# A change to a kernel

A Trainium2 kernel in Tile. Each change is traced through the code before it is run; then its result is given, and at the end why.

## The inputs

From the reference program:

~~~python
kernel_name = 'mk_adj_seq_d2_adj_256_c2c99b'
~~~

The reference program's inputs, by name, type and shape:

~~~text
x: float32 [128, 128, 256]
adj: int32 [128, 128, 128]
L0_gnn_Wq: float32 [256, 256]
L0_gnn_bq: float32 [256]
L0_gnn_Wk: float32 [256, 256]
L0_gnn_bk: float32 [256]
L0_gnn_Wv: float32 [4, 256, 256]
L0_gnn_bv: float32 [4, 256]
L0_gnn_Wo: float32 [256, 256]
L0_gnn_bo: float32 [256]
L0_gnn_W1: float32 [256, 1024]
L0_gnn_b1: float32 [1024]
L0_gnn_W2: float32 [1024, 256]
L0_gnn_b2: float32 [256]
L0_gnn_g1: float32 [256]
L0_gnn_beta1: float32 [256]
L0_gnn_g2: float32 [256]
L0_gnn_beta2: float32 [256]
L1_gnn_W1: float32 [256, 256]
L1_gnn_a1: float32 [512, 1]
L1_gnn_W2: float32 [256, 256]
L1_gnn_a2: float32 [512, 1]
L1_gnn_w_ff1: float32 [256, 1024]
L1_gnn_b_ff1: float32 [1024]
L1_gnn_w_ff2: float32 [1024, 256]
L1_gnn_b_ff2: float32 [256]
L1_gnn_g_ln1: float32 [256]
L1_gnn_b_ln1: float32 [256]
L1_gnn_g_ln2: float32 [256]
L1_gnn_b_ln2: float32 [256]
~~~

## The kernel

This version passes the check below. Parts that the changes do not touch are left out, as marked.

~~~python
import math
from contextlib import ExitStack
import concourse.bass as bass
import concourse.tile as tile
from concourse import mybir
from concourse.masks import make_identity
from concourse._compat import with_exitstack
F32 = mybir.dt.float32
I32 = mybir.dt.int32
AF = mybir.ActivationFunctionType
ALU = mybir.AluOpType
AX = mybir.AxisListType
PSUM = bass.MemoryType.PSUM
# ... lines 14 to 17 left out
P = 128
G = 4
T = G * P
H = 8
class Weights:
    def __init__(self, tc, const, a):
        self.tc, self.nc, self.const, self.a = tc, tc.nc, const, a
        self.queue = tc.nc.scalar
    def tile(self, shape, name, dtype=F32):
        return self.const.tile(shape, dtype, tag=name, name=name)
    def w(self, name, t=None):
        w = self.a[name]
        if t is None:
            t = self.tile([P, w.shape[0] // P, w.shape[1]], "w_" + name)
        self.nc.sync.dma_start(t, w.rearrange("(c p) n -> p c n", p=P))
        return t
    def col(self, name):
        v = self.a[name]
        t = self.tile([P, v.shape[0] // P], "c_" + name)
        with self.nc.allow_non_contiguous_dma(reason="a bias vector as columns"):
            self.queue.dma_start(t, v.rearrange("(c p) -> p c", p=P))
        return t
    def row(self, name, first=None, t=None):
        v = self.a[name]
        n = 1
        for s in v.shape:
            n *= s
        n = first or n
        if t is None:
            t = self.tile([P, n], "r_" + name)
        self.queue.dma_start(
            t, bass.AP(tensor=v.tensor, offset=v.offset, ap=[[0, P], [1, n]])
        )
        return t
    def row_sum(self, n1, n2, t=None):
        r1, r2 = self.row(n1), self.row(n2, t=t)
        self.nc.gpsimd.tensor_add(r1, r1, r2)
        return r1
    def constants(self):
        nc = self.nc
        self.ident = self.tile([P, P], "ident")
        make_identity(nc, self.ident)
        self.ones = self.tile([P, P // 4], "ones")
        nc.vector.memset(self.ones, 1.0)
        self.eps = self.tile([P, 1], "eps")
        nc.vector.memset(self.eps, EPS)
        self.lo = self.tile([P, 1], "lo")
        nc.vector.memset(self.lo, LO)
        self.none = self.tile([1, 1], "none")
        self.mhalf = self.tile([P, G], "mhalf")
        nc.vector.memset(self.mhalf, -0.5)
    def columns(self, wt, arow, scr, name):
        nch, d = wt.shape[1], wt.shape[2]
        wa = self.tile([P, nch, 2], "wa_" + name)
        for c in range(nch):
            for s in range(2):
                self.nc.vector.scalar_tensor_tensor(
                    scr, wt[:, c, :], 1.0, arow[:, s * d : (s + 1) * d],
# ... lines 76 to 78 left out
def over(r, n=G):
    return r[:, None, :].to_broadcast([P, n, r.shape[1]])
def flat(t):
    return t.rearrange("p b d -> p (b d)")
def fast_pass(ctx, tc, a, out):
    nc = tc.nc
    x, xT, adjT = a["x"], a["xT"], a["adjT"]
    TOK, D = x.shape
    NG = TOK // T
    NCH = D // P
    DH = D // H
    HC = P // DH
    FF = a["L0_gnn_W1"].shape[1]
    NF = FF // P
    SCALE = 1.0 / math.sqrt(DH)
    const = ctx.enter_context(tc.tile_pool(name="const", bufs=1))
    io = ctx.enter_context(tc.tile_pool(name="io", bufs=4))
    w2p = ctx.enter_context(tc.tile_pool(name="work", bufs=2))
    w3p = ctx.enter_context(tc.tile_pool(name="work3", bufs=3))
    w1p = ctx.enter_context(tc.tile_pool(name="work1", bufs=1))
# ... lines 99 to 105 stand in the diff
        xt = (w2p if g == 1 else w1p).tile(
            [P, NCH, T], F32, tag="yT" if g == 1 else "xT", name=f"xT_{g}"
        )
        nc.sync.dma_start(
            xt, xT[:, g * T : (g + 1) * T].rearrange("(c p) t -> p c t", p=P)
        )
        return xt
    def load_rest(g):
        ad = w3p.tile([P, G, P], I32, tag="adj", name=f"adj_{g}")
        nc.sync.dma_start(ad, adjT[:, g * G : (g + 1) * G, :])
        xr = io.tile([P, G, D], F32, tag="x", name=f"x_{g}")
        nc.sync.dma_start(
            xr, x[g * T : (g + 1) * T, :].rearrange("(b p) d -> p b d", p=P)
        )
        return ad, xr
    def entered(g):
# ... lines 122 to 143 stand in the diff
        n = math.prod(shape)
# ... lines 145 to 165 stand in the diff
    g1r = k.row("L0_gnn_g1")
    be1b2 = k.row_sum("L0_gnn_beta1", "L0_gnn_b2", cut(D))
    second = entered(1)
    w2 = forms("L0_gnn_W2")
    NU = D + 4
    gw = flat(w1p.tile([P, G, NU], F32, tag="wh", name="gw"))[:, : 2 * NCH * D].rearrange(
        "p (i c n) -> p i c n", i=2, c=NCH
    )
    ga = flat(w1p.tile([P, G, D + 2], F32, tag="yh", name="ga"))[:, : 4 * D].rearrange(
        "p (i n) -> p i n", i=2
    )
    for i in range(2):
        k.w(f"L1_gnn_W{i + 1}", gw[:, i])
        k.row(f"L1_gnn_a{i + 1}", t=ga[:, i])
    g2c, be2c = k.col("L0_gnn_g2"), k.col("L0_gnn_beta2")
    g2r, be2r = k.row("L0_gnn_g2"), k.row("L0_gnn_beta2")
    u1, c1 = forms("L1_gnn_w_ff1"), k.col("L1_gnn_b_ff1")
    u2 = forms("L1_gnn_w_ff2")
    h1c, he1c = k.col("L1_gnn_g_ln1"), k.col("L1_gnn_b_ln1")
    h1r = k.row("L1_gnn_g_ln1")
    he1c2 = k.row_sum("L1_gnn_b_ln1", "L1_gnn_b_ff2", cut(D))
    h2r, he2r = k.row("L1_gnn_g_ln2"), k.row("L1_gnn_b_ln2")
    def mm_tile(name):
        return ps_s.tile([P, T], F32, tag="s", name=name)
    wu = k.tile([P, NCH, NU], "wu")
    def graph_weights():
        scr = small2.tile([P, 2, P], F32, tag="x22", name="gscr")
        wa1 = k.columns(gw[:, 0], ga[:, 0], flat(scr), "1")
# ... lines 194 to 200 stand in the diff
            pt = mm_tile(f"pgt_{m}")
            for c in range(NCH):
                nc.tensor.transpose(
                    pt[:, c * P : (c + 1) * P], gw[:, 0, c, m * P : (m + 1) * P], k.ident
                )
            nc.scalar.copy(gw1T[:, m, :], pt[:, :D])
        yield
        for m in range(NCH):
            pu = mm_tile(f"pgw_{m}")
            for cols, rhs in ((slice(0, D), gw[:, 1]), (slice(D, D + 2), wa2)):
                for c in range(NCH):
                    nc.tensor.matmul(
                        pu[:, cols], gw1T[:, c, m * P : (m + 1) * P], rhs[:, c, :],
                        start=(c == 0), stop=(c == NCH - 1),
                    )
            nc.scalar.copy(wu[:, m, : D + 2], pu[:, : D + 2])
        nc.vector.tensor_copy(wu[:, :, D + 2 :], wa1)
        yield
    c_adj = k.tile([P, NG], "c_adj")
    c_att = k.tile([P, 2, NG, 2], "c_att")
    c_gat = k.tile([P, NG, 2, G], "c_gat")
    c_out = k.tile([P, NG, G, 2], "c_out")
    seeded = ps_1.tile([P, T], F32, tag="fb", name="seeded")
    def transposed(y, gc, bc, n):
        yT = w2p.tile([P, NCH, T], F32, tag="yT", name="yT_" + n)
        for c in range(NCH):
            pt = ps_s.tile([P, T], F32, tag="s", name=f"pt_{n}_{c}")
# ... lines 228 to 231 left out
            nc.scalar.activation(
                yT[:, c, :], pt, AF.Identity, bias=bc[:, c : c + 1], scale=gc[:, c : c + 1]
# ... lines 234 to 237 left out
    def variances(S, i, bs):
        if ("mv", i) not in S:
            S["mv", i] = (
                c_out[:, S["g"]] if i == 3
                else small.tile([P, G, 2], F32, tag="mv", name=f"mv_{i}_{S['g']}")
            )
        st = small.tile([P, 2, 6], F32, tag="st", name=f"st_{i}_{S['g']}_{bs.start}")
        for b in range(bs.start, bs.stop):
            nc.vector.bn_stats(st[:, b % 2, :], S["x"][:, b, :])
        for b in range(bs.start, bs.stop):
            nc.vector.bn_aggr(S["mv", i][:, b, :], st[:, b % 2, :])
    def added(S, i, p, po):
        x = flat(S["x"][:, pair(p), :])
        nc.vector.tensor_add(x, po, x)
        variances(S, i, pair(p))
    def root(S, i, bs=slice(0, G)):
        n = f"{i}_{S['g']}_{bs.start}"
# ... lines 255 to 257 left out
    def normed(S, i, bs=slice(0, G)):
        x, mv, rs = S["x"], S["mv", i], S["rs", i]
        scalar = i < 3 or bs.stop - bs.start < G
        if scalar:
            sh = small.tile([P, G], F32, tag="sh", name=f"sh_{i}_{S['g']}_{bs.start}")
# ... lines 263 to 265 left out
        for b in range(bs.start, bs.stop):
            if scalar:
                nc.scalar.activation(
                    x[:, b, :], x[:, b, :], AF.Identity, bias=sh[:, b : b + 1],
# ... lines 270 to 278 left out
    def scaled(S, i, step, ps=range(G // 2)):
        for p in ps:
            x = S["x"][:, pair(p)]
            op = (nc.vector.tensor_mul, nc.vector.tensor_add)[step]
            op(x, x, over(rows[i][step], 2))
    def norm(S, i):
        root(S, i)
        yield
        normed(S, i)
        yield
        for step in range(2):
            scaled(S, i, step)
            yield
    TH = T // 2
    def turned(S, i):
        n = f"{i}_{S['g']}"
        S["xT", i + 1] = yT = transposed(S["x"], *cols[i], n)
        if i == 1:
            return
        S["yS", i + 1] = ys = w1p.tile([P, 4, TH], F32, tag="yS", name="yS_" + n)
        a11, a21, a12, a22 = (yT[:, c, h * TH : (h + 1) * TH] for c in range(2) for h in range(2))
        nc.vector.tensor_sub(ys[:, 2], a11, a21)
        nc.vector.tensor_add(ys[:, 0], a21, a22)
        nc.vector.tensor_sub(ys[:, 1], a22, ys[:, 2])
        nc.vector.tensor_sub(ys[:, 3], a12, ys[:, 1])
    def ffn(S, i, wa, ba, func, wb_):
        n = f"{i}_{S['g']}"
        yT, ys, x = S["xT", i], S["yS", i], S["x"]
        a11, _, a12, a22 = (yT[:, c, h * TH : (h + 1) * TH] for c in range(2) for h in range(2))
        s1, s2, s3, s4 = (ys[:, m] for m in range(4))
# ... lines 309 to 312 left out
        def product(bank, form, m, r, start=False):
            for s in range(2):
                f = 2 * r + s
                nc.tensor.matmul(
                    bank[:, s * TH : (s + 1) * TH], wa[:, form, 0, f * P : (f + 1) * P], m,
                    start=start and s == 0, stop=True, skip_group_check=True,
                )
        def product2(bank, form, m, start=False):
            for s in range(2):
                for f in range(NF // 2):
                    nc.tensor.matmul(
                        bank[:, s * P : (s + 1) * P], m[:, f, s * P : (s + 1) * P],
                        wb_[:, form, f, :], start=start and s + f == 0, stop=True,
                        skip_group_check=True,
                    )
        def hidden(k2, h, r=None):
            f0, f1 = (0, NF // 2) if r is None else (2 * r, 2 * r + 2)
            return hT[:, k2 * NF // 2 + f0 : k2 * NF // 2 + f1, h * TH : (h + 1) * TH]
        def activated(src, r, k2, h):
            o = hidden(k2, h, r)
            for s in range(2):
                f = k2 * NF // 2 + 2 * r + s
                nc.scalar.activation(
                    o[:, s], o[:, s] if src is None else src[:, s * TH : (s + 1) * TH], func,
                    bias=ba[:, f : f + 1],
# ... lines 338 to 340 left out
        def begun(r):
            pa = ps_1.tile([P, T], F32, tag="fa", name=f"ph1_{n}_{r}")
            product(pa, B11, a11, r, True)
            return pa
        pa = begun(0)
        nc.scalar.copy(seeded, pa)
        yield
        for r in range(RN):
            rs = slice(2 * r, 2 * r + 2)
            pe = ps_1.tile([P, T], F32, tag="fe", name=f"ph7_{n}_{r}")
            product(pe, T3, s3, r, True)
            p7 = w1p.tile([P, T], F32, tag="p7", name=f"p7_{n}_{r}")
            nc.scalar.copy(p7, pe)
            yield
            product(seeded, T2, s2, r)
            p16 = w1p.tile([P, T], F32, tag="p16", name=f"p16_{n}_{r}")
            nc.scalar.copy(p16, seeded)
            yield
            product(pa, B21, a12, r)
            activated(pa, r, 0, 0)
            yield
            product(seeded, T1, s1, r)
            nc.vector.tensor_add(hidden(1, 1, r), halves(seeded), halves(p7))
            activated(None, r, 1, 1)
            yield
            product(pe, T4, a22, r)
            nc.vector.tensor_add(hidden(0, 1, r), halves(pe), halves(p16))
# ... lines 368 to 372 left out
            product(seeded, B22, s4, r)
# ... lines 374 to 377 left out
            if r + 1 < RN:
                nc.scalar.copy(seeded, pa)
            yield
        def quarter(q, k2):
            return x[:, pair(q), k2 * P : (k2 + 1) * P]
        def bank(t):
            return t[:, : 2 * P].rearrange("p (b d) -> p b d", b=2)
        def part(name):
            return small2.tile([P, 2, P], F32, tag=name, name=f"{name}_{n}")
        pa = ps_1.tile([P, T], F32, tag="fa", name=f"po1_{n}")
        product2(pa, B11, hidden(0, 0), True)
        nc.scalar.copy(seeded[:, : 2 * P], pa[:, : 2 * P])
        yield
        pe = ps_1.tile([P, T], F32, tag="fe", name=f"po7_{n}")
        product2(pe, T3, h3, True)
        x22 = part("x22")
        nc.vector.tensor_add(x22, bank(pe), quarter(1, 1))
        yield
        product2(seeded, T2, h2)
        x21 = part("x21")
        nc.vector.tensor_add(x21, bank(seeded), quarter(1, 0))
        yield
        product2(pa, B21, hidden(1, 0))
        nc.vector.tensor_add(quarter(0, 0), bank(pa), quarter(0, 0))
        yield
        product2(seeded, T1, hidden(0, 1))
        nc.vector.tensor_add(quarter(1, 1), bank(seeded), x22)
# ... lines 405 to 408 left out
        product2(pe, T4, hidden(1, 1))
        nc.vector.tensor_add(quarter(1, 0), bank(pe), x21)
        variances(S, i, pair(1))
        yield
        product2(seeded, B22, hidden(1, 0))
        nc.vector.tensor_add(quarter(0, 1), bank(seeded), quarter(0, 1))
# ... lines 415 to 417 left out
    def first_ffn(S):
        yield from ffn(S, 1, w1, b1, AF.Gelu, w2)
    def second_ffn(S):
        yield from ffn(S, 3, u1, c1, AF.Relu, u2)
    def table(func):
        nc.scalar.activation(k.none, k.eps[:1], func)
    gelu, exp = lambda: table(AF.Gelu), lambda: table(AF.Exp)
    def in_order(*steps):
        for s in steps:
            if callable(s):
                s()
                continue
            gen, n = s if isinstance(s, tuple) else (s, 1)
            for _ in range(n):
                next(gen, None)
    def prepared(S):
# ... lines 434 to 471 stand in the diff
                for s in range(HC):
                    rs = slice(s * DH, (s + 1) * DH)
                    nc.tensor.matmul(
                        pss[s][:, u, c, :], kT[rs, c, bs], qT[rs, c, bs],
                        start=True, stop=True,
                    )
# ... lines 478 to 483 stand in the diff
        )
        for s in range(HC):
            nc.vector.tensor_mul(
                pm[:, s], S["e", p][:, s],
                S["ad"][:, pair(p), None, :].to_broadcast([P, 2, NCH, P]),
            )
    def sums(S, p):
        e, pm = S["e", p], S["pm", p]
# ... lines 492 to 503 stand in the diff
                        d0 = r * D + c * P + s * DH
                        nc.tensor.matmul(
                            pav[s * DH : (s + 1) * DH, u, c, :],
# ... lines 507 to 512 stand in the diff
            rd, pden, AF.Identity, accum_out=c_att[:, 1, g, p : p + 1]
        )
        nc.scalar.activation(
            pden, pden, AF.Relu, bias=k.lo, scale=-1.0, accum_out=c_att[:, 0, g, p : p + 1]
        )
        yield
        nc.vector.reciprocal(rd[:, 0], rd[:, 0])
        yield
        nc.vector.reciprocal(rd[:, 1], rd[:, 1])
        for u in range(2):
            bs = slice((2 * p + u) * P, (2 * p + u + 1) * P)
            nc.vector.tensor_mul(oT[:, :, bs], pav[:, u], rd[:, u])
        yield
# ... lines 526 to 538 stand in the diff
                for c in range(NCH):
                    nc.tensor.matmul(
                        po[:, s * D : (s + 1) * D], oT[:, c, b * P : (b + 1) * P], wo[:, c, :],
# ... lines 542 to 547 stand in the diff
        if direct:
            for b in range(G):
                nc.tensor.matmul(
                    pr[:, b * P : (b + 1) * P], columns[:, b : b + 1].to_broadcast([P, P]), k.ident,
                    start=True, stop=True,
                )
            return pr.rearrange("p (b i) -> p b i", b=G)
# ... lines 555 to 574 stand in the diff
        for b in range(G):
            nc.vector.scalar_tensor_tensor(
                s[:, b, :], s[:, b, :], 1.0, S["ad"][:, b, :],
                op0=ALU.mult, op1=ALU.mult, accum_out=den[:, b : b + 1],
            )
        rd = small.tile([P, G], F32, tag="gr", name="gr_" + n)
        nc.vector.tensor_scalar(rd, den, LO, None, op0=ALU.max)
        nc.vector.reciprocal(rd, rd)
        nc.vector.tensor_mul(s, s, rd[:, :, None].to_broadcast([P, G, P]))
        yield
    def layer1(S):
        n, yT = str(S["g"]), S["xT", 2]
        wh = w1p.tile([P, G, NU], F32, tag="wh", name="wh_" + n)
        for b in range(G):
            pw = ps_s.tile([P, T], F32, tag="s", name=f"pw_{n}_{b}")
            for c in range(NCH):
                nc.tensor.matmul(
                    pw[:, :NU], yT[:, c, b * P : (b + 1) * P], wu[:, c, :],
                    start=(c == 0), stop=(c == NCH - 1),
                )
            nc.scalar.copy(wh[:, b, :], pw[:, :NU])
            if b % 2:
                yield
        target = spread(wh[:, :, D + 3], n + "_0", S["direct"] == 0)
        yield
        yield from edges(target, wh[:, :, D + 2 : D + 3], S, 0)
        yh = w1p.tile([P, G, D + 2], F32, tag="yh", name="yh_" + n)
        for b in range(G):
            py = ps_s.tile([P, T], F32, tag="s", name=f"py_{n}_{b}")
            nc.tensor.matmul(
# ... lines 605 to 611 stand in the diff
        for p in range(G // 2):
            po = ps_s.tile([P, T], F32, tag="s", name=f"pg2_{n}_{p}")
            for s in range(2):
                b = 2 * p + s
                nc.tensor.matmul(
                    po[:, s * D : (s + 1) * D], S["att"][:, b, :], yh[:, b, :D],
                    start=True, stop=True,
                )
            added(S, 2, p, po)
        yield
    def store(S, bs=slice(0, G)):
        t0 = S["g"] * T
        nc.sync.dma_start(
            out[t0 + bs.start * P : t0 + bs.stop * P, :].rearrange("(b p) d -> p b d", p=P),
            S["x"][:, bs],
        )
    ok = k.tile([P, 5], "ok")
    ext = k.tile([P, 5], "ext")
    def checks():
        gat = c_gat.rearrange("p g l b -> p (g l b)")
        for i, (t, op) in enumerate(
# ... lines 633 to 635 left out
            )
        ):
            nc.vector.tensor_reduce(ext[:, i : i + 1], t, AX.X, op)
        nc.vector.tensor_scalar(ok[:, 0:1], ext[:, 0:1], LO, None, op0=ALU.is_ge)
        nc.vector.tensor_scalar(ok[:, 1:3], ext[:, 1:3], HI, None, op0=ALU.is_le)
        nc.vector.tensor_scalar(ok[:, 3:5], ext[:, 3:5], 0.0, None, op0=ALU.is_le)
    ET = mybir.EngineType
    with tc.manual_schedule(engines={ET.PE, ET.Activation, ET.DVE, ET.SP, ET.Pool}):
        for _ in range(4):
            nc.tensor.matmul(seeded, k.ident, over(k.ident), start=True, stop=True)
        none = iter(())
        st = [first, second] + [None] * (NG - 2)
        S1 = st[1]
# ... lines 649 to 663 stand in the diff
        for g in range(NG - 1):
            S, S1 = st[g], st[g + 1]
# ... lines 666 to 705 stand in the diff
        f2 = second_ffn(S1)
        in_order(f2, n3, (f2, 3), n2, n3, (f2, 4), n2, n3, (f2, 4), n3, lambda: store(S), (f2, 2))
        checks()
        in_order((f2, 6))
        root(S1, 3, pair(1))
        in_order(f2)
        normed(S1, 3, pair(1))
        in_order(f2)
        root(S1, 3, pair(0))
        for p in (1, 0):
            if p == 0:
                normed(S1, 3, pair(0))
# ... lines 718 to 724 stand in the diff
    nc.vector.tensor_reduce(good[:, 0:1], same, AX.X, ALU.min)
    nc.vector.tensor_reduce(good[:, 1:2], ok, AX.X, ALU.min)
    nc.vector.tensor_mul(good[:, 2:3], good[:, 0:1], good[:, 1:2])
    pf = mm_tile("pflag")
    nc.tensor.matmul(pf[:1, :1], good[:, 2:3], k.ones[:, 0:1], start=True, stop=True)
    bad = k.tile([1, 1], "bad", I32)
    nc.vector.tensor_scalar(bad, pf[:1, :1], float(P), None, op0=ALU.is_lt)
    flag = nc.values_load(bad[0:1, 0:1], min_val=0, max_val=1)
    return flag
def general_pass(ctx, tc, a, out):
    nc = tc.nc
    x, xT, adjT = a["x"], a["xT"], a["adjT"]
    TOK, D = x.shape
    NG = TOK // T
    NCH = D // P
    DH = D // H
    HC = P // DH
    R = a["L0_gnn_Wv"].shape[0]
    FF = a["L0_gnn_W1"].shape[1]
    NF = FF // P
    SCALE = 1.0 / math.sqrt(DH)
    const = ctx.enter_context(tc.tile_pool(name="g_const", bufs=1))
    io = ctx.enter_context(tc.tile_pool(name="g_io", bufs=1))
    wp = ctx.enter_context(tc.tile_pool(name="g_work", bufs=1))
    small = ctx.enter_context(tc.tile_pool(name="g_small", bufs=4))
    ps_s = ctx.enter_context(tc.tile_pool(name="g_ps_s", bufs=2, space=PSUM))
    ps_av = ctx.enter_context(tc.tile_pool(name="g_ps_av", bufs=1, space=PSUM))
    ps_mm = ctx.enter_context(tc.tile_pool(name="g_ps_mm", bufs=3, space=PSUM))
    k = Weights(tc, const, a)
    k.constants()
    neg = k.tile([P, 1], "neg")
    nc.vector.memset(neg, NEG)
    wq, wk, bq, bk = k.w("L0_gnn_Wq"), k.w("L0_gnn_Wk"), k.col("L0_gnn_bq"), k.col("L0_gnn_bk")
    wv = k.tile([P, NCH, R, D], "wv")
    for c in range(NCH):
        nc.sync.dma_start(
            wv[:, c], a["L0_gnn_Wv"][:, c * P : (c + 1) * P, :].rearrange("r p n -> p r n")
        )
    bv = k.row("L0_gnn_bv")
    wo, bo = k.w("L0_gnn_Wo"), k.row("L0_gnn_bo")
    w1, b1, w2 = k.w("L0_gnn_W1"), k.col("L0_gnn_b1"), k.w("L0_gnn_W2")
    g1c, be1c, g2c, be2c = (
        k.col("L0_gnn_" + v) for v in ("g1", "beta1", "g2", "beta2")
    )
    g1r, g2r, be2r = k.row("L0_gnn_g1"), k.row("L0_gnn_g2"), k.row("L0_gnn_beta2")
    be1b2 = k.row_sum("L0_gnn_beta1", "L0_gnn_b2")
    u1, c1, u2 = k.w("L1_gnn_w_ff1"), k.col("L1_gnn_b_ff1"), k.w("L1_gnn_w_ff2")
    h1c, he1c, h1r = k.col("L1_gnn_g_ln1"), k.col("L1_gnn_b_ln1"), k.row("L1_gnn_g_ln1")
    he1c2 = k.row_sum("L1_gnn_b_ln1", "L1_gnn_b_ff2")
    h2r, he2r = k.row("L1_gnn_g_ln2"), k.row("L1_gnn_b_ln2")
    scr = k.tile([P, D], "scr")
    def gat_weights(s):
        w = k.w("L1_gnn_W" + s)
        wa = k.columns(w, k.row("L1_gnn_a" + s), scr, s)
# ... lines 779 to 781 left out
        for c in range(NCH):
            nc.vector.tensor_copy(wb[:, c, :], wa[:, c, 1:2].to_broadcast([P, P]))
        return wt, wb
    gats = gat_weights("1"), gat_weights("2")
    def mm_tile(name):
        return ps_mm.tile([P, T], F32, tag="mm", name=name)
    def normed(t, n):
        st = small.tile([P, G, 6], F32, tag="st", name="gst_" + n)
        mv = small.tile([P, G, 2], F32, tag="mv", name="gmv_" + n)
        for b in range(G):
            nc.vector.bn_stats(st[:, b, :], t[:, b, :])
            nc.vector.bn_aggr(mv[:, b, :], st[:, b, :])
        sd = small.tile([P, G], F32, tag="sd", name="gsd_" + n)
        nc.scalar.activation(sd, mv[:, :, 1], AF.Sqrt, bias=k.eps)
# ... lines 796 to 804 left out
    def scaled(y, gr, br, n):
        o = wp.tile([P, G, D], F32, tag="res", name="gres_" + n)
        nc.gpsimd.tensor_mul(o, y, over(gr))
        nc.gpsimd.tensor_add(o, o, over(br))
        return o
    def transposed(y, gc, bc, n):
        yT = wp.tile([P, NCH, T], F32, tag="yT", name="gyT_" + n)
        for c in range(NCH):
            pt = mm_tile(f"gpt_{n}_{c}")
# ... lines 814 to 817 left out
            nc.scalar.activation(
                yT[:, c, :], pt, AF.Identity, bias=bc[:, c : c + 1], scale=gc[:, c : c + 1]
            )
        return yT
    def projected(pairs, res, n):
        t = wp.tile([P, G, D], F32, tag="t", name="gt_" + n)
        for p in range(G // 2):
            po = mm_tile(f"gpo_{n}_{p}")
            for s in range(2):
                ops = pairs(2 * p + s)
                for f, (lhs, rhs) in enumerate(ops):
                    nc.tensor.matmul(
                        po[:, s * D : (s + 1) * D], lhs, rhs,
                        start=(f == 0), stop=(f == len(ops) - 1),
                    )
            nc.vector.tensor_add(
                flat(t[:, 2 * p : 2 * p + 2, :]), po, flat(res[:, 2 * p : 2 * p + 2, :])
            )
        return t
# ... lines 837 to 849 left out
    def attention(oT, qT, kT, v, ad, b):
# ... lines 851 to 853 left out
        for u in range(HC // 2):
            pss = ps_s.tile([P, 2, 4, P], F32, tag="s", name=f"gps_{n}_{u}")
# ... lines 856 to 876 left out
            pm = wp.tile([P, R, 4, P], F32, tag="pm", name=f"gpm_{n}_{u}")
# ... lines 878 to 898 left out
        rd = wp.tile([P, 2, P], F32, tag="rd", name="grd_" + n)
        nc.vector.reciprocal(rd, pav[:, 2:4, :])
        nc.vector.tensor_mul(oT[:, :, bs], pav[:, 0:2, :], rd)
    def gat(hT, weights, mask, n):
        wt, wb = weights
        wh = wp.tile([P, G, D + 1], F32, tag="wh", name="gwh_" + n)
# ... lines 905 to 912 left out
        pb = mm_tile("gpb_" + n)
        for c in range(NCH):
            nc.tensor.matmul(pb, wb[:, c, :], hT[:, c, :], start=(c == 0), stop=(c == NCH - 1))
        s = wp.tile([P, G, P], F32, tag="gs", name="ggs_" + n)
# ... lines 917 to 930 left out
        rd = small.tile([P, G], F32, tag="gr", name="ggr_" + n)
        nc.vector.reciprocal(rd, den)
        att = wp.tile([P, G, P], F32, tag="att", name="gatt_" + n)
        nc.gpsimd.tensor_mul(att, s, rd[:, :, None].to_broadcast([P, G, P]))
        return wh, att
    with tc.For_i(0, NG, 1) as g:
        t0 = g * T
        xt = io.tile([P, NCH, T], F32, tag="xT", name="gxT")
        nc.sync.dma_start(xt, xT[:, bass.ds(t0, T)].rearrange("(c p) t -> p c t", p=P))
        ad = io.tile([P, G, P], I32, tag="adj", name="gadj")
# ... lines 941 to 944 left out
        qT = wp.tile([P, NCH, T], F32, tag="qT", name="gqT")
        kT = wp.tile([P, NCH, T], F32, tag="kT", name="gkT")
        for o, w, bias in ((qT, wq, bq), (kT, wk, bk)):
            for m in range(NCH):
                pq = mm_tile(f"gpq_{m}")
# ... lines 950 to 956 left out
        nc.vector.tensor_scalar(mask, ad, 0.0, None, op0=ALU.is_le)
        oT = wp.tile([P, NCH, T], F32, tag="oT", name="goT")
        for b in range(G):
            v = wp.tile([P, R * D], F32, tag="v", name=f"gv_{b}")
            rr = T // D
            for m in range(R // rr):
                pv = mm_tile(f"gpv_{b}_{m}")
# ... lines 964 to 981 left out
        wh, att = gat(yT, gats[0], mask, "0")
# ... lines 983 to 991 left out
        wh, att = gat(hT1, gats[1], mask, "1")
# ... lines 993 to 1004 left out
def kernel(**inputs):
# ... lines 1006 to 1013 left out
    B, N, D = x.shape
# ... lines 1015 to 1030 left out
~~~

## The check

Each version is built for the chip and then run in the instruction-level simulator with its race detector on. The run must end, and the outputs must be finite and agree with the reference within bounds. A version can fail by a data race, a semaphore race, a deadlock, NaN or inf, wrong values, a read of memory that it has not written, or a refusal by the build. The simulator fills memory that was never written with NaN and refuses most reads of bytes that still belong to an earlier tile. Tile gives a tile its slot at its first write; tiles of one tag take their slots in the order in which the code first writes them, while other ready work may be reordered; a deadlock over slots is found when the kernel is built.

## Change 1, to the kernel above

~~~diff
--- before.py
+++ after.py
@@ -99,7 +99,7 @@
     small = ctx.enter_context(tc.tile_pool(name="small", bufs=4))
     small2 = ctx.enter_context(tc.tile_pool(name="small2", bufs=1))
     dram = ctx.enter_context(tc.tile_pool(name="dram", bufs=2, space=bass.MemoryType.DRAM))
-    ps_s = ctx.enter_context(tc.tile_pool(name="ps_s", bufs=4, space=PSUM))
+    ps_s = ctx.enter_context(tc.tile_pool(name="ps_s", bufs=2, space=PSUM))
     ps_1 = ctx.enter_context(tc.tile_pool(name="ps_1", bufs=1, space=PSUM))
     k = Weights(tc, const, a)
     def load_xT(g):
@@ -122,22 +122,21 @@
         xt = load_xT(g)
         ad, xr = load_rest(g)
         return dict(xt=xt, ad=ad, x=xr, g=g, direct={NG - 1: 0, NG - 2: 1}.get(g, 2))
-    k.constants()
-    first = dict(g=0, direct=0, xt=load_xT(0))
-    wq, wk = k.w("L0_gnn_Wq"), k.w("L0_gnn_Wk")
-    bq, bk = k.col("L0_gnn_bq"), k.col("L0_gnn_bk")
-    wv = k.tile([P, NCH, 2, D], "wv")
-    for c in range(NCH):
-        nc.sync.dma_start(
-            wv[:, c], a["L0_gnn_Wv"][0:2, c * P : (c + 1) * P, :].rearrange("r p n -> p r n")
-        )
-    bv = k.row("L0_gnn_bv", 2 * D)
-    first["ad"], first["x"] = load_rest(0)
-    for c in range(NCH):
-        nc.vector.tensor_sub(wv[:, c, 1], wv[:, c, 1], wv[:, c, 0])
-    nc.vector.tensor_sub(bv[:, D:], bv[:, D:], bv[:, :D])
-    bo = k.row("L0_gnn_bo")
-    k.queue = nc.sync
+    B11, B21, B22, T4, T1, T2, T3 = range(7)
+    def halved(name, half):
+        kh, nh = half(0).shape[0] // 2, half(0).shape[1]
+        w = k.tile([P, 7, kh // P, nh], "w_" + name)
+        for i, j, h in ((B11, 0, 0), (B21, 1, 0), (T1, 0, 1), (B22, 1, 1)):
+            nc.sync.dma_start(
+                w[:, i], half(h)[j * kh : (j + 1) * kh, :].rearrange("(c p) n -> p c n", p=P)
+            )
+        return w
+    def forms(name):
+        nh = a[name].shape[1] // 2
+        return halved(name, lambda h: a[name][:, h * nh : (h + 1) * nh])
+    def combined(w):
+        for o, p, q in ((T3, B22, T1), (T1, T1, B11), (T2, B22, T1), (T4, B21, T2)):
+            nc.gpsimd.tensor_sub(w[:, o], w[:, p], w[:, q])
     temp = flat(w1p.tile([P, NF, T], F32, tag="hT", name="temp"))
     taken = [0]
     def cut(*shape):
@@ -145,21 +144,21 @@
         taken[0] += n
         t = temp[:, taken[0] - n : taken[0]]
         return t.rearrange("p (c n) -> p c n", c=shape[0]) if len(shape) > 1 else t
-    B11, B21, B22, T4, T1, T2, T3 = range(7)
-    def forms(name):
-        kh, nh = a[name].shape[0] // 2, a[name].shape[1] // 2
-        w = k.tile([P, 7, kh // P, nh], "w_" + name)
-        for i, j, h in ((B11, 0, 0), (B21, 1, 0), (B22, 1, 1), (T1, 0, 1)):
-            nc.sync.dma_start(
-                w[:, i],
-                a[name][j * kh : (j + 1) * kh, h * nh : (h + 1) * nh].rearrange(
-                    "(c p) n -> p c n", p=P
-                ),
-            )
-        return w
-    def combined(w):
-        for o, p, q in ((T3, B22, T1), (T1, T1, B11), (T2, B22, T1), (T4, B21, T2)):
-            nc.gpsimd.tensor_sub(w[:, o], w[:, p], w[:, q])
+    k.constants()
+    first = dict(g=0, direct=0, xt=load_xT(0))
+    wqk = halved("qk", lambda h: a["L0_gnn_W" + "qk"[h]])
+    bq, bk = k.col("L0_gnn_bq"), k.col("L0_gnn_bk")
+    wv = halved("v", lambda h: a["L0_gnn_Wv"][h])
+    bvs, bv = k.row("L0_gnn_bv", 2 * D, cut(2 * D)), k.tile([P, D], "bv")
+    b0 = k.tile([P, NCH], "b0")
+    with nc.allow_non_contiguous_dma(reason="a bias vector as columns"):
+        nc.scalar.dma_start(b0, a["L0_gnn_bv"][0].rearrange("(c p) -> p c", p=P))
+    first["ad"], first["x"] = load_rest(0)
+    for w, b in ((T1, B11), (B22, B21)):
+        nc.vector.tensor_sub(wv[:, w], wv[:, w], wv[:, b])
+    nc.vector.tensor_sub(bv, bvs[:, D:], bvs[:, :D])
+    bo = k.row("L0_gnn_bo")
+    k.queue = nc.sync
     wo = k.w("L0_gnn_Wo")
     g1c, be1c = k.col("L0_gnn_g1"), k.col("L0_gnn_beta1")
     w1, b1 = forms("L0_gnn_W1"), k.col("L0_gnn_b1")
@@ -194,7 +193,7 @@
         yield
         wa2 = k.columns(gw[:, 1], ga[:, 1], flat(scr), "2")
         yield
-        gw1T = flat(w2p.tile([P, G, P], F32, tag="spread", name="gw1T")).rearrange(
+        gw1T = flat(w1p.tile([P, G, P], F32, tag="spread", name="gw1T")).rearrange(
             "p (c n) -> p c n", c=NCH
         )
         for m in range(NCH):
@@ -434,38 +433,127 @@
         g, xr, ad = S["g"], S["x"], S["ad"]
         for p in range(G // 2):
             nc.vector.tensor_add(xr[:, pair(p)], xr[:, pair(p)], over(bo, 2))
-        scr = w2p.tile([P, G, P], F32, tag="gs", name=f"scr_{g}")
+        scr = w1p.tile([P, G, P], F32, tag="gs", name=f"scr_{g}")
         nc.vector.scalar_tensor_tensor(
             flat(scr), flat(ad), 1.0, flat(ad),
             op0=ALU.subtract, op1=ALU.mult, accum_out=c_adj[:, g : g + 1],
         )
     def projections(S):
         n, xt = str(S["g"]), S["xt"]
-        for o, w, bias in (("qT", wq, bq), ("kT", wk, bk)):
+        for h, (o, bias) in enumerate((("qT", bq), ("kT", bk))):
             S[o] = w1p.tile([P, NCH, T], F32, tag=o, name=f"{o}_{n}")
             for m in range(NCH):
                 pq = mm_tile(f"pq_{n}_{m}")
                 for c in range(NCH):
                     nc.tensor.matmul(
-                        pq, w[:, c, m * P : (m + 1) * P], xt[:, c, :],
+                        pq, wqk[:, PLAIN[c][h], 0, m * P : (m + 1) * P], xt[:, c, :],
                         start=(c == 0), stop=(c == NCH - 1),
                     )
                 nc.scalar.activation(S[o][:, m, :], pq, AF.Identity, bias=bias[:, m : m + 1])
                 yield
+        S["v"] = v = w1p.tile([P, G, 2 * D], F32, tag="v", name="v_" + n)
         for b in range(G):
-            S["v", b] = v = w1p.tile([P, 2 * D], F32, tag=f"v{b}", name=f"v_{n}_{b}")
             pv = mm_tile(f"pv_{n}_{b}")
-            for c in range(NCH):
-                nc.tensor.matmul(
-                    pv, xt[:, c, b * P : (b + 1) * P], wv[:, c].rearrange("p r d -> p (r d)"),
-                    start=(c == 0), stop=(c == NCH - 1),
-                )
-            nc.vector.tensor_add(v, pv, bv)
+            for h in range(2):
+                for c in range(NCH):
+                    nc.tensor.matmul(
+                        pv[:, h * D : (h + 1) * D], xt[:, c, b * P : (b + 1) * P],
+                        wv[:, PLAIN[c][h], 0, :], start=(c == 0), stop=(c == NCH - 1),
+                    )
+            nc.scalar.copy(v[:, b, :D], pv[:, :D])
+            nc.vector.tensor_add(v[:, b, D:], pv[:, D:], bv)
+            yield
+    PLAIN = ((B11, T1), (B21, B22))
+    def projected(S):
+        n, xt = str(S["g"]), S["xt"]
+        a11, a21, a12, a22 = (xt[:, c, h * TH : (h + 1) * TH] for c in range(2) for h in range(2))
+        xs = w1p.tile([P, NCH, T], F32, tag="oT", name="xS_" + n)
+        s1, s2, s3, s4 = (xs[:, c, h * TH : (h + 1) * TH] for c in range(2) for h in range(2))
+        nc.vector.tensor_sub(s3, a11, a21)
+        nc.vector.tensor_add(s1, a21, a22)
+        nc.vector.tensor_sub(s2, a22, s3)
+        nc.vector.tensor_sub(s4, a12, s2)
+        yield
+        qk = [
+            w1p.tile([P, NCH, T], F32, tag=o, name=f"{o}_{n}") for o in ("qT", "kT")
+        ]
+        S["qT"], S["kT"] = qk
+        S["v"] = v = w1p.tile([P, G, 2 * D], F32, tag="v", name="v_" + n)
+        for values in range(2):
+            if values:
+                tmp = flat(w1p.tile([P, G, NU], F32, tag="wh", name="pv17_" + n))
+            else:
+                tmp = w1p.tile([P, HC, 2, NCH, P], F32, tag="pm", name="pq17_" + n)
+                tmp = tmp.rearrange("p s u c i -> p (s u c i)")
+            p1, p7 = (
+                tmp[:, i * T : (i + 1) * T].rearrange("p (s t) -> p s t", s=2) for i in range(2)
+            )
+            p16 = w1p.tile([P, 2, NCH, P], F32, tag="rd", name=f"p{'qv'[values]}16_{n}")
+            p16 = p16.rearrange("p u c i -> p u (c i)")
+            x, y = (
+                ps_1.tile([P, T], F32, tag=t, name=f"p{'qv'[values]}{t}_{n}") for t in ("qa", "qb")
+            )
+            x2, y2 = (t.rearrange("p (s t) -> p s t", s=2) for t in (x, y))
+            def product(bank, form, m, start=False):
+                for s in range(2):
+                    if values:
+                        ops = m[:, s * P : (s + 1) * P], wv[:, form, 0, :]
+                    else:
+                        ops = wqk[:, form, 0, s * P : (s + 1) * P], m
+                    nc.tensor.matmul(
+                        bank[:, s * TH : (s + 1) * TH], *ops, start=start and s == 0, stop=True,
+                        skip_group_check=True,
+                    )
+            def result(k2, h):
+                if values:
+                    return v[:, 2 * h : 2 * h + 2, k2 * D : (k2 + 1) * D]
+                return qk[k2][:, :, h * TH : (h + 1) * TH]
+            def biased(o, t, k2):
+                if values and k2:
+                    nc.vector.tensor_add(o, t, over(bv, 2))
+                elif values:
+                    nc.scalar.copy(o, t)
+                else:
+                    for c in range(2):
+                        nc.scalar.activation(
+                            o[:, c], t[:, c], AF.Identity, bias=(bq, bk)[k2][:, c : c + 1]
+                        )
+            product(x, B11, a11, True)
+            yield
+            biased(p1, x2, 0)
+            yield
+            product(y, B21, a12, True)
+            yield
+            nc.vector.tensor_add(result(0, 0), y2, p1)
+            yield
+            product(x, T2, s2)
+            yield
+            biased(p16, x2, 0)
+            yield
+            product(y, T3, s3, True)
+            yield
+            biased(p7, y2, 1)
+            yield
+            product(x, T1, s1)
+            yield
+            nc.vector.tensor_add(result(1, 1), x2, p7)
+            yield
+            product(y, T4, a22)
+            yield
+            nc.vector.tensor_add(result(0, 1), y2, p16)
+            yield
+            product(x, B22, s4)
+            yield
+            biased(result(1, 0), x2, 1)
             yield
     def scores(S, p):
         qT, kT = S["qT"], S["kT"]
         n = f"{S['g']}_{p}"
-        pss = [ps_s.tile([P, 2, NCH, P], F32, tag="s", name=f"ps_{n}_{s}") for s in range(HC)]
+        banks = ((ps_1, "qa"), (ps_1, "qb"), (ps_s, "s"), (ps_s, "s"))
+        pss = [
+            pool.tile([P, 2, NCH, P], F32, tag=t, name=f"ps_{n}_{s}")
+            for s, (pool, t) in enumerate(banks if p == 0 else banks[2:] + banks[:2])
+        ]
         for u in range(2):
             bs = slice((2 * p + u) * P, (2 * p + u + 1) * P)
             for c in range(NCH):
@@ -478,6 +566,8 @@
         S["e", p] = e = w1p.tile([P, HC, 2, NCH, P], F32, tag="e", name="e_" + n)
         for s in range(HC):
             nc.scalar.activation(e[:, s], pss[s], AF.Exp, scale=SCALE)
+            if s == 1:
+                yield
     def masked(S, p):
         S["pm", p] = pm = w1p.tile(
             [P, HC, 2, NCH, P], F32, tag="pm", name=f"pm_{S['g']}_{p}"
@@ -492,12 +582,8 @@
         n = f"{S['g']}_{p}"
         pden = ps_s.tile([P, 2, NCH, P], F32, tag="s", name="pden_" + n)
         pav = ps_1.tile([P, 2, NCH, P], F32, tag="av", name="pav_" + n)
-        for s in range(HC):
-            nc.tensor.matmul(
-                pden[s * DH : (s + 1) * DH], k.ones, e[:, s], start=True, stop=True
-            )
         for u in range(2):
-            v = S["v", 2 * p + u]
+            v = S["v"][:, 2 * p + u]
             for c in range(NCH):
                 for r, m in enumerate((e, pm)):
                     for s in range(HC):
@@ -507,6 +593,10 @@
                             v[:, d0 : d0 + DH], m[:, s, u, c, :],
                             start=(r == 0), stop=(r == 1),
                         )
+        for s in range(HC):
+            nc.tensor.matmul(
+                pden[s * DH : (s + 1) * DH], k.ones, e[:, s], start=True, stop=True
+            )
         g, oT = S["g"], S["oT"]
         rd = w1p.tile([P, 2, NCH, P], F32, tag="rd", name="rd_" + n)
         nc.scalar.activation(
@@ -526,13 +616,7 @@
     def attention(S):
         n = str(S["g"])
         S["oT"] = oT = w1p.tile([P, NCH, T], F32, tag="oT", name="oT_" + n)
-        for p in range(G // 2):
-            scores(S, p)
-            yield
-            masked(S, p)
-            yield
-            yield from sums(S, p)
-        for p in range(G // 2):
+        def output(p):
             po = mm_tile(f"pwo_{n}_{p}")
             for s in range(2):
                 b = 2 * p + s
@@ -542,6 +626,18 @@
                         start=(c == 0), stop=(c == NCH - 1),
                     )
             added(S, 0, p, po)
+        for p in range(G // 2):
+            parts = scores(S, p)
+            next(parts)
+            if p == 0:
+                yield
+            next(parts, None)
+            yield
+            masked(S, p)
+            yield
+            yield from sums(S, p)
+        for p in range(G // 2):
+            output(p)
             yield
     def spread(columns, n, direct):
         pr = ps_s.tile([P, T], F32, tag="s", name="pr_" + n)
@@ -555,20 +651,21 @@
         nc.tensor.transpose(pr[:G, :P], columns, k.ident)
         line = small2.tile([G, P], F32, tag="line", name="line_" + n)
         nc.vector.tensor_copy(line, pr[:G, :P])
-        t = w2p.tile([P, G, P], F32, tag="spread", name="spread_" + n)
+        t = w1p.tile([P, G, P], F32, tag="spread", name="spread_" + n)
         hbm = dram.tile([G, P], F32, tag="hbm", name="hbm_" + n)
         nc.sync.dma_start(hbm, line)
         nc.sync.dma_start(t, hbm.partition_broadcast(P))
         return t
     def edges(target, source, S, l):
         n = f"{S['g']}_{l}"
-        S["att"] = s = w2p.tile([P, G, P], F32, tag="gs", name="gs_" + n)
+        S["att"] = s = w1p.tile([P, G, P], F32, tag="gs", name="gs_" + n)
         for b in range(G):
             nc.scalar.activation(
                 s[:, b, :], target[:, b, :], AF.Identity, bias=source[:, b, :]
             )
         yield
         nc.vector.scalar_tensor_tensor(s, s, ALPHA, s, op0=ALU.mult, op1=ALU.max)
+        yield
         nc.scalar.activation(s, s, AF.Exp)
         yield
         den = c_gat[:, S["g"], l, :]
@@ -605,7 +702,8 @@
                 py[:, : D + 2], S["att"][:, b, :], wh[:, b, : D + 2], start=True, stop=True
             )
             nc.scalar.copy(yh[:, b, :], py[:, : D + 2])
-        yield
+            if b % 2:
+                yield
         target = spread(yh[:, :, D + 1], n + "_1", S["direct"] < 2)
         yield
         yield from edges(target, yh[:, :, D : D + 1], S, 1)
@@ -649,15 +747,23 @@
         gwu, pr, at = graph_weights(), projections(first), attention(first)
         pr1, at1 = projections(S1), attention(S1)
         n0, n1_, n0_ = norm(first, 0), norm(first, 1), norm(S1, 0)
-        prepared(first)
+        def output_bias():
+            pb = mm_tile("pb0")
+            for c in range(NCH):
+                nc.tensor.matmul(
+                    pb[:, :D], b0[:, c : c + 1].to_broadcast([P, P]), wo[:, c, :],
+                    start=(c == 0), stop=(c == NCH - 1),
+                )
+            nc.vector.tensor_add(bo, bo, pb[:, :D])
+            prepared(first)
         in_order(
-            lambda: combined(w1), (pr, 4), at, (pr, 2), at, (pr, 2), at, lambda: combined(w2), (at, 3), (pr1, 2),
-            (at, 2), (pr1, 2), (at, 3), pr1, at, at1, n0, n0, pr1, at1, lambda: turned(first, 0), (at1, 2),
+            lambda: combined(w1), (pr, 4), (at, 2), (pr, 2), at, (pr, 2), at, output_bias, lambda: combined(w2), (at, 3), (pr1, 2),
+            (at, 2), (pr1, 2), (at, 3), pr1, at, (at1, 2), n0, n0, pr1, at1, lambda: turned(first, 0), (at1, 2),
         )
         f1 = first_ffn(first)
         prepared(S1)
         in_order(
-            gelu, lambda: combined(u1), (f1, 4), pr1, f1, f1, at1, at1, f1, pr1, f1, n0, at1, (f1, 2), n0, f1, at1,
+            gelu, (f1, 4), pr1, f1, f1, at1, at1, f1, pr1, lambda: combined(wqk), lambda: combined(wv), lambda: combined(u1), f1, n0, at1, (f1, 2), n0, f1, at1,
             (f1, 3), gwu, at1, f1, gwu, f1, at1, gwu,
             f1, at1, f1, gwu, at1, lambda: combined(u2), f1, n0_, f1, n0_, (f1, 3), lambda: turned(S1, 0), n1_, (n0_, 2),
         )
@@ -666,40 +772,49 @@
             more = g + 2 < NG
             f1, f2 = first_ffn(S1), second_ffn(S)
             n1, n2 = norm(S1, 1), norm(S, 2)
-            pr = at = n0 = none
+            at = n0 = none
+            if g == 0:
+                st[2] = entered(2)
+                pr = projected(st[2])
             if more:
-                S2 = st[g + 2] = entered(g + 2)
-                pr, at, n0 = projections(S2), attention(S2), norm(S2, 0)
-            ready = (lambda: prepared(S2)) if more else (lambda: None)
+                S2 = st[g + 2]
+                at, n0 = attention(S2), norm(S2, 0)
             ahead = lambda: turned(S, 2)
+            ready = (lambda: prepared(st[g + 2])) if more else (lambda: None)
             if g == 0:
                 in_order((f1, 2), n1_, pr, (f1, 2), lambda: turned(S, 1), f1, (n1_, 2), f1)
                 l1 = layer1(S)
                 in_order(
-                    l1, l1, l1, f1, l1, f1, pr, l1, (f1, 2), l1, pr, (f1, 2), l1, f1, pr, l1, (f1, 2), exp, l1, l1, pr, f1, l1, f1,
-                    f1, l1, n2, f1, at, n2, at, f1, pr, pr, lambda: turned(S, 2), (at, 3), f1, f1, pr, n1, pr
+                    l1, l1, l1, f1, (pr, 2), l1, f1, (pr, 2), (l1, 2), f1, (pr, 2), f1, l1, (pr, 2), f1, (pr, 2), f1, l1, l1, f1, l1,
+                    (pr, 2), f1, l1, (pr, 2), exp, (at, 2), f1, (l1, 2),
                 )
             else:
                 n3 = norm(st[g - 1], 3)
                 in_order(
-                    pr, lambda: turned(S1, 0), pr, *(() if more else (f2_,)), f1, f2_, n3, f1, n0_, (f1, 4), n0_, (f1, 2), n3, l1, f1, f1, l1, n3,
-                    (f1, 3), pr, n3, lambda: store(st[g - 1]), f1, f1, exp, l1, l1, pr, f1, l1, f1,
-                    f1, l1, n2, f1, at, n2, at, f1, pr, pr, *((ahead,) if more else ()), (at, 3), f1,
-                    f1, pr, n1, *(() if more else (ahead,)),
-                )
+                    pr, lambda: turned(S1, 0), (pr, 2), *(() if more else (f2_,)), f1, l1, gelu, (pr, 2), f2_, n3, f1, l1, pr,
+                    n0_, f1, (pr, 2), (f1, 3), n0_, l1, f1, (pr, 2), l1, f1, n3, (pr, 2), f1, l1, f1, n3, (pr, 2),
+                    (f1, 3), n3, lambda: store(st[g - 1]), f1, (n1_, 2), exp, (at, 2), f1, (l1, 3),
+                )
+            in_order(
+                f1, (pr, 2), l1, f1, at, (pr, 2), f1, (pr, 2), l1, n2, f1, (pr, 2), n2, (pr, 2), f1, f1, (pr, 2), ahead, at, f1, n1,
+            )
             if not more:
                 break
             l1 = layer1(S1)
+            pr = none
+            if g + 3 < NG:
+                st[g + 3] = entered(g + 3)
+                pr = projected(st[g + 3])
             in_order(
-                (f2, 2), n1, pr, (n2, 2), f2, at, (f2, 2), lambda: turned(S1, 1), (f2, 2), at, (n1, 2),
-                (f2, 2), l1, at, ready, (f2, 4), l1, f2, at, f2, l1, (f2, 2), at, at, f2, at, n0, l1, f2,
-                n0, l1, gelu, f2, l1, *((f2,) if g + 3 < NG else ()),
-            )
-            n0_, f2_ = n0, f2
+                f2, at, (f2, 2), n1, at, f2, at, f2, lambda: turned(S1, 1), (f2, 2), at, (n2, 2), (f2, 2),
+                at, f2, l1, ready, (f2, 3), l1, f2, at, f2, l1, (f2, 2), at, at, f2, at, n0, l1, f2,
+                n0, l1, pr, f2, *((f2,) if g + 3 < NG else ()),
+            )
+            n0_, n1_, f2_ = n0, n1, f2
         in_order(f2, n1, (f2, 2), lambda: turned(S1, 1))
         l1 = layer1(S1)
         in_order(
-            (f2, 2), (l1, 3), f2, l1, (f2, 2), l1, n1, (f2, 2), l1, n1, (f2, 2), l1, f2, l1, n2, f2, l1, l1, n2, (f2, 3), l1, (f2, 2), l1,
+            (f2, 2), (l1, 3), f2, l1, (f2, 2), (l1, 2), n1, (f2, 2), (l1, 2), n1, (f2, 2), l1, f2, l1, n2, f2, (l1, 2), l1, n2, (f2, 3), l1, (f2, 2), l1,
         )
         n2, n3 = norm(S1, 2), norm(S, 3)
         in_order(n2, f2, n2, (f2, 3), lambda: turned(S1, 2))
@@ -718,7 +833,7 @@
             for step in range(2):
                 scaled(S1, 3, step, (p,))
             store(S1, pair(p))
-    same = flat(w2p.tile([P, G, P], F32, tag="gs", name="same"))[:, : NG * G * 2]
+    same = flat(w1p.tile([P, G, P], F32, tag="gs", name="same"))[:, : NG * G * 2]
     fin = c_out.rearrange("p g b s -> p (g b s)")
     nc.vector.tensor_tensor(same, fin, fin, op=ALU.is_equal)
     good = k.tile([P, 3], "good")
~~~

### Trace

1. The diff, hunk by hunk.
 - `ps_s` goes from 4 to 2 buffers.
 - `halved` is new, and `forms` is built on it. Wq/Wk become `wqk` and Wv becomes a 7-form `wv`. `bvs` is cut from `temp`; `bv` and `b0` are new.
 - Tags "spread" and "gs" move from `w2p` to `w1p`.
 - `projections` indexes forms through `PLAIN` and writes one `v` tile [P, G, 2D].
 - `projected` is a new generator on PSUM tags "qa" and "qb", borrowing SBUF tags "oT", "pm", "wh", "rd".
 - `scores` uses qa, qb and two "s" banks and becomes a generator. `sums` reads `S["v"][:, 2 * p + u]`, with the pden matmuls after pav.
 - `attention`, `edges` and `layer1` gain yields.
 - The step lists are rewritten, with `output_bias` and `combined(wqk)`, `combined(wv)` added.
 - `same` moves to `w1p`.

2. PSUM space. `ps_1` has tags fa, fb, fe, av, qa, qb: six banks. With two "s" slots that is 8 banks, and the Trainium skill's PSUM page gives 8 banks of 2 KiB per partition. Each tile is [P, 512] F32 = 2 KiB. It fits exactly.

3. Weight forms. With D = 256 (two chunks), `kh` = 128 and `nh` = 256, so a form is [P, 1, 256]. `halved` puts rows 0–127 of Wq in B11, rows 128–255 of Wq in B21, Wk's in T1 and B22. `PLAIN[c][h]` gives B11/T1 for c=0 and B21/B22 for c=1, which matches. For `wv`, T1 and B22 become V1 minus V0 by the two `tensor_sub` calls, as the old code had it.

4. Does `combined(wqk)` overwrite T1 while a plain projection still needs it? `projections` has 4 + 4 = 8 yields. `pr` gets 4+2+2 = 8. `pr1` gets 2+2+1+1 = 6 in the first list, then two more before `lambda: combined(wqk)`: 8. All plain reads are traced before the overwrite, so Tile orders it after them.

5. Bias. `bvs` in `temp` is read by one `tensor_sub` into `bv`, long before `hT` takes the slot. Value half 0 no longer gets its bias. `output_bias` adds b0 @ Wo to `bo` by a broadcast stationary operand, before `prepared(first)` reads `bo`. Attention weights sum to one, so the values agree. `output_bias` stands before the first `output`.

6. Can two "s" slots deadlock while `spread` holds one? `layer1` now yields 15 times: 2 for wh, 1 for spread, 4 in edges, 2 for py, 1 for spread, 4 in edges, 1 at the end. For g=0 the spread calls are l1 calls 3 and 10. Between 3 and 4 stand f1 and (pr, 2); between 10 and 11 stand (pr, 2) and f1. These use fa, fb, fe, qa, qb only. `(at, 2)`, which needs both "s" slots, comes after l1 call 11 has read the target. Closed for g=0.

7. The yields of `projected`. One follows the four `xs` operations. Each `values` trip then has, in order: product B11, p1, product B21, result(0,0), product T2, p16, product T3, p7, product T1, result(1,1), product T4, result(0,1), product B22, result(1,0). That is 14 yields, so 1 + 14 + 14 = 29 calls. q and k are complete at call 15. Values occupy calls 16 to 29, and the last call writes `biased(result(1, 0), x2, 1)`, which is `v[:, 0:2, D:2D]`.

8. Calls of `pr` at g=0. The first list has one `pr`. The second list has seven `(pr, 2)` before `exp, (at, 2)`. The total is 15, exactly q and k, so `scores` finds them written.
 The common list is `f1, (pr, 2), l1, f1, at, (pr, 2), f1, (pr, 2), l1, n2, f1, (pr, 2), n2, (pr, 2), f1, f1, (pr, 2), ahead, at, f1, n1`. It has six `(pr, 2)`, so 12 calls and a running total of 27.
 Call 27 is values step 12, the write of result(0,1). Calls 28 and 29 are not made there.

9. Are they made later? After the common list the code sets `pr = none` or `pr = projected(st[g + 3])`. The generator for group 2 is dropped at 27. Product B22 and result(1,0) for the values are never issued.

10. Who reads those bytes? The yields of `attention` for p=0: call 1 ends inside scores, call 2 ends scores, call 3 ends `masked`, call 4 runs `sums` to its first yield. At g=0, `(at, 2)` gives 1–2, the first `at` of the common list gives 3, and the one after `ahead` gives 4.
 As a check on the count: 13 calls are needed (6 + 5 + 2). The tail has nine `at`, and 4 + 9 = 13. The attention count agrees, so call 4 is indeed `sums(S2, 0)`.
 `sums` takes `v = S["v"][:, 2 * p + u]` for u = 0, 1 and slices `v[:, d0 : d0 + DH]` with `d0 = r * D + c * P + s * DH`. For r = 1 that lies in columns D to 2D of batches 0 and 1, precisely result(1,0).

11. Could another line write these columns of group 2's tile? `S["v"]` is created once in `projected`, under tag "v" with bufs=1. result(0,0) and result(0,1) cover columns 0 to D. result(1,1) covers batches 2–3, columns D to 2D. Nothing else writes it. The slot last held group 1's `v`, from `projections`, so the bytes are an earlier tile's.

12. Is the count the same for a middle group? The tail gives one `pr`. The else list gives 1+2+2+1+2+2+2+2 = 14, total 15; the common list adds 12, again 27. The same two calls are missing for every later group. `entered(2)` is called unconditionally at g=0, so a group 2 exists.

13. The remaining borrowed tags. "wh" is taken by p1/p7 of the values at call 17; at g=0 layer1 last reads its `wh` at l1 call 9, which is earlier. "pm" scratch ends with q/k, before `masked`. "rd" scratch is last read at call 27, before `sums` writes `rd`. "oT" for `xs` is last read before `sums` writes `oT`. The qa/qb tiles of scores p=0 are read by both exps within `(at, 2)`, before the values take those banks. No earlier cycle shows.

14. Forecast. Groups 0 and 1 use the plain path with full counts. Group 2's `sums` with p=0 should then read `v[:, 0:2, 256:512]`, which no instruction wrote under that tile. This holds on any schedule, since the writing instruction is not in the program. The simulator should refuse that read as bytes still belonging to an earlier tile, before wrong values can be compared.

Verdict before the run: it reads memory that it has not written, or goes out of bounds (chance of passing: 6 in 100).

### Result

The version read memory that it had not written, or went out of bounds.

~~~text
RuntimeError: Attempt to read data for sbuf tensor v_2_1031 (id: 123) accessed memory that's potentially conflicting with
  - v_1_456 (line 454, 
~~~

## Trying a fix

Steps 7 to 11 found it. In the message `v_2` is the tile being read, and `v_1`, named with line 454, is the earlier one whose bytes it met; the rest is cut. A repair supplies calls 28 and 29 before the `at` after `ahead`. The shared list serves `g == 0` and, as step 12 counts, middle groups.

~~~diff
--- before.py
+++ after.py
@@ -797,5 +797,5 @@
                 )
             in_order(
-                f1, (pr, 2), l1, f1, at, (pr, 2), f1, (pr, 2), l1, n2, f1, (pr, 2), n2, (pr, 2), f1, f1, (pr, 2), ahead, at, f1, n1,
+                f1, (pr, 2), l1, f1, at, (pr, 2), f1, (pr, 2), l1, n2, f1, (pr, 2), n2, (pr, 2), f1, (pr, 2), f1, (pr, 2), ahead, at, f1, n1,
             )
             if not more:
~~~

Seven pairs follow the fifteen earlier calls, so all 29 run and `v[:, 0:2, D:]` is written before `sums` reads it. The two calls touch only "qa", `xs` and `v`: no new tile is taken, `scores` for p=1 takes "qa" later, and `oT` takes the slot of `xs` only inside `sums`. The products, recounted, match the plain ones in value and bias. What remains is a slot cycle or race that the stop hid in later groups. Chance of passing: 88 in 100.

The patched version passed the check.

The pass confirms that two more calls close the fault in the simulator, and that no race the simulator can see was hidden behind the stop; the patched version was not run on a chip. The try also feared a slot cycle that the stop hid, and that was wrong: a deadlock over slots is found when the kernel is built, and change 1 had already been built when its run stopped. The patch cures: the missing write is now issued. It gives up no part of the change. The forecast's "touch only "qa", `xs` and `v`" is too narrow: the calls also read `wv` and `bv`. Another mend, not run, is one pair elsewhere in the shared list before the `at` after `ahead`.

## Why change 1 failed

The rule comes from the code: a step of a generator that is never requested is never emitted, and rebinding `pr` drops what is left. Before the change `projections` needed 8 calls, and the lists at `g == 0` made 9 before the tail, so the projections were complete. On a chip the unpatched version would be harmed (not run): group 2 would use group 1's stale values.

The trace in hindsight. Steps 7 to 10 decided it and hold, with step 11 for the earlier owner and step 12 for the later groups.

The doubts left open about two "s" slots (step 6, followed only for g = 0) and the borrowed tags (step 13) are settled for the simulator by the patched version passing. Step 13's `sums` and `scores` orders were read from printed lines. Step 6 took the PSUM tags of `ffn` partly past left-out lines.

To carry over. When work is moved into a hand-stepped generator, count its yields against the calls made in every list before the variable is rebound, and check which later reader needs the results of the last calls.
